# Two pre-norm graph layers: adjacency mixing, then masked eight-head attention

A Trainium2 kernel in Tile, and a series of changes to it. Each change is traced through the code, then its result is given.

The kernel normalises 128 batches of 128 nodes by 512 features, mixes them with `adj` and `L0_gnn_weight`, normalises again, then runs masked eight-head attention, a projection and a third normalisation. The large products use a seven-product block scheme (`PLAN`) on TensorE, accumulating in PSUM banks that VectorE and ScalarE evacuate. Transposes of `h1` and of the attention probabilities across 32-row quarters are done by a round trip through DRAM (`exchange`, `exchange_back`) followed by `nc.vector.transpose`. After some set-up, every step is an event in a heap: `put(t, f, *a)` queues it, and the last loop pops events by time, so the times fix the order in which instructions are issued under `tc.manual_schedule()`. Pools with a few slots per tag hold the tiles in flight, and the last eight batches follow their own tables counted from `TAIL`.

## The reference

~~~python
import numpy as np
import jax
import jax.numpy as jnp
def _softmax(x, axis=-1):
    return jax.nn.softmax(x, axis=axis)
def _gelu(x):
    return jax.nn.gelu(x, approximate=True)
def _silu(x):
    return jax.nn.silu(x)
def _sigmoid(x):
    return jax.nn.sigmoid(x)
def _layernorm(x, axis=-1, eps=1e-5):
    m = jnp.mean(x, axis=axis, keepdims=True)
    v = jnp.var(x, axis=axis, keepdims=True)
    return (x - m) / jnp.sqrt(v + eps)
def _scatter_add(tgt, idx, src, axis=0):
    return tgt.at[idx].add(src)
def _segment_sum(src, seg, n):
    return jax.ops.segment_sum(src, seg, n)
kernel_name = 'mk_adj_preln_d2_adj_512_4bbcff'
def setup_inputs(seed: int = 0):
    np.random.seed(seed)
    _w = jnp.asarray
    def _rec_inputs():
        import jax
        import jax.numpy as jnp
        _gk = jax.random.key(seed)
        x = -0.0003929 + 0.9999 * jax.random.normal(jax.random.fold_in(_gk, 1), (128, 128, 512), jnp.float32)
        _w = (1.0 + jnp.arange(128, dtype=jnp.float32)) ** -0.5
        _w = _w / _w.mean()
        _pij = jnp.clip(0.0625 * _w[:, None] * _w[None, :], 0.0, 1.0)
        _a = jax.random.uniform(jax.random.fold_in(_gk, 2), (128, 128)) < _pij
        _a = jnp.logical_or(_a, jnp.eye(128, dtype=bool))
        _af = _a.astype(jnp.float32)
        _af = _af * jax.random.uniform(jax.random.fold_in(_gk, 3), (128, 128), jnp.float32, 0.05, 1)
        adj = _af
        return x, adj
    x, adj = _rec_inputs()
    def _L0_gnn_setup():
        import jax, jax.numpy as jnp
        import numpy as np
        B, N, D, O = (8, 4096, 512, 512)
        key = jax.random.key(seed)
        k1, k2, k3, k4 = jax.random.split(key, 4)
        x = jax.random.normal(k1, (B, N, D), dtype=jnp.float32)
        adj = jax.random.uniform(k2, (N, N), dtype=jnp.float32)
        weight = jax.random.normal(k3, (D, O), dtype=jnp.float32) * 0.02
        bias = jax.random.normal(k4, (O,), dtype=jnp.float32) * 0.02
        return {'x': x, 'adj': adj, 'weight': weight, 'bias': bias}
    _L0_gnn_all = _L0_gnn_setup()
    _L0_gnn_in = {k: v for k, v in _L0_gnn_all.items() if k in ('weight', 'bias', )}
    del _L0_gnn_all
    def _L1_gnn_setup():
        import jax, jax.numpy as jnp
        import numpy as np
        B, N, D, H = (16, 1025, 512, 8)
        LN_EPS = 1e-05
        def _make_mask(key, n):
            n_proto = n - 1
            adj = jax.random.bernoulli(key, 0.03, (n_proto, n_proto)).astype(jnp.float32)
            adj = jnp.clip(adj + adj.T + jnp.eye(n_proto, dtype=jnp.float32), 0.0, 1.0)
            mask = jnp.zeros((n, n), dtype=jnp.float32)
            mask = mask.at[0, :].set(1.0).at[:, 0].set(1.0)
            mask = mask.at[1:, 1:].set(adj)
            return mask
        key = jax.random.key(seed)
        ks = jax.random.split(key, 7)
        s = 1.0 / np.sqrt(D)
        return {'x': jax.random.normal(ks[0], (B, N, D), dtype=jnp.float32), 'w_qkv': jax.random.uniform(ks[1], (D, 3 * D), dtype=jnp.float32, minval=-s, maxval=s), 'w_proj': jax.random.uniform(ks[2], (D, D), dtype=jnp.float32, minval=-s, maxval=s), 'b_proj': jnp.zeros((D,), dtype=jnp.float32), 'ln_gamma': jnp.ones((D,), dtype=jnp.float32), 'ln_beta': jnp.zeros((D,), dtype=jnp.float32), 'attn_mask': _make_mask(ks[3], N)}
    _L1_gnn_all = _L1_gnn_setup()
    _L1_gnn_in = {k: v for k, v in _L1_gnn_all.items() if k in ('w_qkv', 'w_proj', 'b_proj', 'ln_gamma', 'ln_beta', )}
    del _L1_gnn_all
    return {
        "x": x,
        "adj": adj,
        "L0_gnn_weight": _L0_gnn_in["weight"],
        "L0_gnn_bias": _L0_gnn_in["bias"],
        "L1_gnn_w_qkv": _L1_gnn_in["w_qkv"],
        "L1_gnn_w_proj": _L1_gnn_in["w_proj"],
        "L1_gnn_b_proj": _L1_gnn_in["b_proj"],
        "L1_gnn_ln_gamma": _L1_gnn_in["ln_gamma"],
        "L1_gnn_ln_beta": _L1_gnn_in["ln_beta"],
    }
def reference(x, adj, L0_gnn_weight, L0_gnn_bias, L1_gnn_w_qkv, L1_gnn_w_proj, L1_gnn_b_proj, L1_gnn_ln_gamma, L1_gnn_ln_beta):
    import jax
    import jax.numpy as jnp
    def _L0_gnn_ref(x, adj, weight, bias):
        import jax, jax.numpy as jnp
        import numpy as np
        B, N, D, O = (8, 4096, 512, 512)
        y = jnp.einsum('nm,bmd->bnd', adj, x)
        out = jnp.einsum('bnd,do->bno', y, weight) + bias
        return out
    def _L1_gnn_ref(x, w_qkv, w_proj, b_proj, ln_gamma, ln_beta, attn_mask):
        import jax, jax.numpy as jnp
        import numpy as np
        B, N, D, H = (16, 1025, 512, 8)
        LN_EPS = 1e-05
        def _make_mask(key, n):
            n_proto = n - 1
            adj = jax.random.bernoulli(key, 0.03, (n_proto, n_proto)).astype(jnp.float32)
            adj = jnp.clip(adj + adj.T + jnp.eye(n_proto, dtype=jnp.float32), 0.0, 1.0)
            mask = jnp.zeros((n, n), dtype=jnp.float32)
            mask = mask.at[0, :].set(1.0).at[:, 0].set(1.0)
            mask = mask.at[1:, 1:].set(adj)
            return mask
        b, n, d = x.shape
        hd = d // H
        scale = hd ** (-0.5)
        qkv = (x @ w_qkv).reshape(b, n, 3, H, hd).transpose(2, 0, 3, 1, 4)
        q, k, v = (qkv[0], qkv[1], qkv[2])
        attn = jnp.einsum('bhnd,bhmd->bhnm', q, k) * scale
        attn = jnp.where(attn_mask[None, None] == 0, -jnp.inf, attn)
        attn = jax.nn.softmax(attn, axis=-1)
        o = jnp.einsum('bhnm,bhmd->bhnd', attn, v).transpose(0, 2, 1, 3).reshape(b, n, d)
        o = o @ w_proj + b_proj
        mu = jnp.mean(o, axis=-1, keepdims=True)
        var = jnp.mean(jnp.square(o - mu), axis=-1, keepdims=True)
        ln = (o - mu) * jax.lax.rsqrt(var + LN_EPS) * ln_gamma + ln_beta
        return o + ln
    h = jnp.maximum(_layernorm(x, axis=-1), 0.0)
    x = x + _L0_gnn_ref(h, adj, L0_gnn_weight, L0_gnn_bias)
    h = jnp.maximum(_layernorm(x, axis=-1), 0.0)
    x = x + _L1_gnn_ref(h, L1_gnn_w_qkv, L1_gnn_w_proj, L1_gnn_b_proj, L1_gnn_ln_gamma, L1_gnn_ln_beta, adj)
    return x
~~~

## The kernel

This version passes the check below.

~~~python
import heapq
from contextlib import ExitStack
import concourse.bass as bass
import concourse.tile as tile
from concourse import mybir
from concourse.masks import make_identity
from concourse._compat import with_exitstack
F32 = mybir.dt.float32
AF = mybir.ActivationFunctionType
ALU = mybir.AluOpType
AX = mybir.AxisListType
P = 128
EPS = 1e-5
MASKED = 1e30
@with_exitstack
def kernel_body(
    ctx: ExitStack,
    tc: tile.TileContext,
    x: bass.AP,
    adj: bass.AP,
    w0: bass.AP,
    b0: bass.AP,
    w_qkv: bass.AP,
    w_proj: bass.AP,
    b_proj: bass.AP,
    gamma: bass.AP,
    beta: bass.AP,
    out: bass.AP,
):
    nc = tc.nc
    B, N, D = x.shape
    H = 8
    HD = D // H
    C = D // P
    G = 4
    Q, R = 4, 32
    F = D // 2
    assert N == P and HD * 2 == P and B % G == 0
    scale = HD ** -0.5
    const = ctx.enter_context(tc.tile_pool(name="const", bufs=1))
    work = ctx.enter_context(tc.tile_pool(name="work", bufs=2))
    stat = ctx.enter_context(tc.tile_pool(name="stat", bufs=8))
    dram = ctx.enter_context(tc.tile_pool(name="dram", bufs=3, space=bass.MemoryType.DRAM))
    psum = ctx.enter_context(tc.tile_pool(name="psum", bufs=1, space=bass.MemoryType.PSUM))
    ctx.enter_context(tc.manual_schedule())
    XS = 8
    LATER = []
    X, H0, YT, X1D, H1, H1T, WQ, QKT, V, S, PT, OT, O, X1B, LEFT0, LEFT1, LEFT2 = ({} for _ in range(17))
    def load(i):
        X[i] = work.tile([P, D], F32, name="x", bufs=XS)
        nc.sync.dma_start(out=X[i], in_=x[i])
    for i in range(2):
        load(i)
    adj_sb = const.tile([P, P], F32)
    nc.scalar.dma_start(out=adj_sb, in_=adj)
    w0_sb = const.tile([P, 7, 2, F], F32)
    wp_sb = const.tile([P, 7, 2, F], F32)
    b0_b = const.tile([P, D], F32)
    bp_b = const.tile([P, D], F32)
    gamma_b = const.tile([P, D], F32)
    beta_b = const.tile([P, D], F32)
    def block(w, row, col):
        return w[row * F:(row + 1) * F, col:col + F].rearrange("(c p) o -> p c o", p=P)
    BLOCKS = (0, 4), (5, 3)
    def load_square(w_sb, w, engs):
        for row, places in enumerate(BLOCKS):
            for col, k in enumerate(places):
                engs[row].dma_start(out=w_sb[:, k], in_=block(w, row, col * F))
    def broadcast(eng, t, src):
        eng.dma_start(out=t, in_=src.partition_broadcast(P))
    def combine(eng, b11, b12, b21, b22, t1, t2, t3, t4):
        eng.tensor_tensor(t1, b12, b11, op=ALU.subtract)
        eng.tensor_tensor(t2, b22, t1, op=ALU.subtract)
        eng.tensor_tensor(t3, b22, b12, op=ALU.subtract)
        eng.tensor_tensor(t4, b21, t2, op=ALU.subtract)
    def combine_square(eng, w):
        combine(eng, w[:, 0], w[:, 4], w[:, 5], w[:, 3], w[:, 1], w[:, 2], w[:, 4], w[:, 6])
    load_square(w0_sb, w0, (nc.scalar, nc.sync))
    for i in range(2, 4):
        load(i)
    broadcast(nc.sync, b0_b, b0)
    KINDS = range(3)
    def qkv_block(kind, row, col):
        return block(w_qkv, row, 2 * D + col * F if kind == 2 else col * D + kind * F)
    SUMS = {(kind, k): dram.tile([P, 2, F], F32, name=f"wt{kind}{k}", bufs=1) for kind in KINDS for k in (1, 2, 4, 6)}
    def load_qkv(kind, *names):
        pieces = []
        for name, bufs, shape in names:
            t = work.tile(shape, F32, name=name, bufs=bufs)
            t = t if len(shape) == 2 else t.rearrange("p a b -> p (a b)") if len(shape) == 3 else \
                t.rearrange("p a b c -> p (a b c)")
            pieces += [t[:, n:n + D].rearrange("p (c o) -> p c o", c=2) for n in range(0, t.shape[1], D)]
        for n in range(4):
            nc.sync.dma_start(out=pieces[n], in_=qkv_block(kind, n // 2, n % 2))
        for k, n in enumerate((0, 4, 5, 3, 6, 2, 7)):
            WQ[0, kind, k] = pieces[n]
        return pieces
    def combine_qkv(eng, t, kind, pieces):
        bs, ts = pieces[:4], pieces[4:8]
        for n, (k, first, second) in enumerate(((1, 1, 0), (2, 3, None), (4, 3, 1), (6, 2, None))):
            second = bs[second] if second is not None else ts[n // 2]
            put(t + 1.5 * n, combine_one, eng, SUMS[kind, k], ts[n], bs[first], second)
    def combine_one(eng, d, t, a, b):
        eng.tensor_tensor(t, a, b, op=ALU.subtract)
        nc.sync.dma_start(out=d, in_=t)
    def fetch(g, kind, k):
        t = WQ[g, kind, k] = work.tile([P, 2, F], F32, name="wq", bufs=5)
        plain = {0: (0, 0), 3: (1, 1), 5: (1, 0)}
        nc.sync.dma_start(out=t, in_=qkv_block(kind, *plain[k]) if k in plain else SUMS[kind, k])
    ident = const.tile([P, P], F32)
    make_identity(nc, ident)
    minus_half = const.tile([P, 2], F32)
    nc.vector.memset(minus_half, -0.5)
    adjT = const.tile([P, P], F32)
    maskb = const.tile([P, P], F32)
    def turn_adj():
        def idle(n):
            p = psum.tile([P, P], F32, tag="c0", name="pidle", bufs=1)
            for _ in range(n):
                nc.tensor.matmul(p, lhsT=ident, rhs=ident, start=True, stop=True)
        idle(5)
        pa = psum.tile([P, P], F32, tag="at", name="pa", bufs=4)
        nc.tensor.transpose(pa, adj_sb, ident)
        nc.scalar.copy(adjT, pa)
        idle(8)
    def make_mask():
        edge = const.tile([P, P], F32)
        some = const.tile([P, 1], F32)
        nc.vector.tensor_scalar(edge, adj_sb, 0.0, None, op0=ALU.not_equal)
        nc.vector.tensor_reduce(some, edge, AX.X, ALU.max)
        nc.vector.reciprocal(some, some)
        nc.vector.tensor_scalar(some, some, 0.0, None, op0=ALU.mult)
        nc.vector.tensor_scalar(edge, edge, 1.0, MASKED, op0=ALU.subtract, op1=ALU.mult)
        nc.vector.tensor_scalar(maskb, edge, some, None, op0=ALU.add)
    def stats_of(srcs):
        w = len(srcs)
        mv = stat.tile([P, 2, nc.vector.BN_AGGR_DIM], F32, name="mv")[:, :w]
        for n, src in enumerate(srcs):
            st = stat.tile([P, nc.vector.BN_STATS_DIM], F32, name="st")
            nc.vector.bn_stats(st, src)
            nc.vector.bn_aggr(mv[:, n], st)
        ve = stat.tile([P, 2], F32, name="ve")[:, :w]
        nc.vector.tensor_scalar(ve, mv[:, :, 1], EPS, None, op0=ALU.add)
        rs = stat.tile([P, 2], F32, name="rs")[:, :w]
        nc.gpsimd.tensor_tensor(rs, ve, minus_half[:, :w], op=ALU.pow)
        shift = stat.tile([P, 2], F32, name="shift")[:, :w]
        def shifts():
            for n in range(w):
                nc.vector.tensor_scalar(shift[:, n:n + 1], mv[:, n, 0:1], rs[:, n:n + 1], -1.0, op0=ALU.mult, op1=ALU.mult)
        return shifts, [dict(bias=shift[:, n:n + 1], scale=rs[:, n:n + 1]) for n in range(w)]
    def exchange(t, b, dst=None):
        w = b.shape[2]
        d = dram.tile([P, Q, w], F32, name=f"d{w}")
        nc.sync.dma_start(out=d, in_=b)
        put(t, exchange_back, b if dst is None else dst, d)
    def exchange_back(dst, d):
        for q in range(Q):
            nc.sync.dma_start(out=dst[q * R:(q + 1) * R, :, :],
                              in_=d[:, q, :].rearrange("(n r) w -> r n w", n=Q))
    def left_factors(t, gap, a11, a12, a21, a22, name):
        s1, s2, s3, s4 = (work.tile(list(a11.shape), F32, name=f"{name}{k}", bufs=1) for k in range(4))
        def combine(k, *a):
            put(t + k * gap, lambda: nc.gpsimd.tensor_tensor(*a[:3], op=a[3]))
        combine(0, s1, a21, a22, ALU.add)
        combine(1, s2, s1, a11, ALU.subtract)
        combine(2, s4, a12, s2, ALU.subtract)
        combine(3, s3, a11, a21, ALU.subtract)
        return a11, s1, s2, s4, s3, a12, a22
    PLAN = (("x", "start", 0), ("y", "start", 3), ("x", "start", 1), ("y", "add", 1), ("x", "add", 3),
            ("z", "add", 0), ("x", "start", 2))
    def seven(tags, product, start, results, after):
        banks = {}
        for k, (b, how, n) in enumerate(PLAN):
            t = yield
            first = k in (0, 1, 5)
            if first:
                banks[b] = psum.tile([P, 2, F], F32, tag=tags[b], name="pz" if b == "z" else f"p{tags[b]}",
                                      bufs=4 if b == "z" else 1)
            product(k, banks[b], first, k in (3, 5, 6))
            if how == "start":
                put(t + after[k], start, n, banks[b])
            else:
                put(t + after[k], add, results[n], banks[b])
    def add(c, p):
        nc.vector.tensor_tensor(c, p.rearrange("p a f -> p (a f)")[:, :c.shape[1]] if len(c.shape) == 2 else p, c,
                                op=ALU.add)
    def norm0(j, t):
        pair = 2 * j, 2 * j + 1
        shifts, args = stats_of([X[i] for i in pair])
        put(t + 3, shifts)
        def relu(i, arg):
            h0 = H0[i] = work.tile([P, D], F32, name="h0", bufs=2)
            nc.scalar.activation(h0, X[i], AF.Relu, **arg)
        def bias(x_):
            nc.gpsimd.tensor_tensor(x_, x_, b0_b, op=ALU.add)
        for i, arg in zip(pair, args):
            put(h0_at(i), relu, i, arg)
            put(h0_at(i) + (6 if i < AHEAD else 2), bias, X[i])
    def mix(i, t):
        p = psum.tile([P, C, P], F32, tag="at", name="pmix", bufs=4)
        for c in range(C):
            nc.tensor.matmul(p[:, c, :], lhsT=H0[i][:, c * P:(c + 1) * P], rhs=adjT, start=True, stop=True)
        del H0[i]
        if i % 2 == 0:
            YT[i // 2] = work.tile([P, C, 2, P], F32, name="yT")
        put(t + 1, nc.scalar.copy, YT[i // 2][:, :, i % 2, :], p)
    def pair_left(j, t, gap, src, left, name):
        y = src.pop(j)
        left[j] = left_factors(t, gap, y[:, 0:2, 0, :], y[:, 2:4, 0, :], y[:, 0:2, 1, :], y[:, 2:4, 1, :], name)
    def pair_chain(left, w_sb, tiles, addend, x, y):
        def product(k, p, first, last):
            for c in range(2):
                nc.tensor.matmul(p[:, 0, :], lhsT=left[k][:, c, :], rhs=w_sb[:, k, c, :], start=first and c == 0,
                                 stop=last and c == 1, skip_group_check=True)
        results = [t[:, n * F:(n + 1) * F] for t in tiles for n in range(2)]
        def start(n, p):
            nc.vector.tensor_tensor(results[n], p[:, 0, :], addend[n // 2][:, n % 2 * F:(n % 2 + 1) * F], op=ALU.add)
        return seven({"x": x, "y": y, "z": "at"}, product, start, results, [1.0] * 7)
    def layer0_whole(i, t):
        p = whole(YT, i, lambda row, col: w0_sb[:, BLOCKS[row][col]])
        put(t + 3.6, nc.vector.tensor_tensor, X[i], p, X[i], ALU.add)
    def layer0(j):
        x01 = X[2 * j], X[2 * j + 1]
        return pair_chain(LEFT0.pop(j), w0_sb, x01, x01, "d0", "d1")
    def norm1(j, t):
        pair = 2 * j, 2 * j + 1
        shifts, args = stats_of([X[i] for i in pair])
        put(t + 3, shifts)
        for n, (i, arg) in enumerate(zip(pair, args)):
            put(t + 3 + n, norm1_out, i, t + 3 + n, arg)
    def norm1_out(i, t, arg):
        h1 = H1[i] = work.tile([P, Q, C, R], F32, name="h1", bufs=4)
        nc.scalar.activation(h1.rearrange("p q c r -> p c q r"), X[i].rearrange("p (c q r) -> p c q r", c=C, q=Q),
                             AF.Relu, **arg)
        exchange(t + 4.5, h1.rearrange("p q c r -> p q (c r)"))
        put(t + (1.5 if i >= AHEAD else 0), keep_x1, i)
    def keep_x1(i):
        if i >= AHEAD:
            nc.gpsimd.tensor_tensor(X[i], X[i], beta_b, op=ALU.add)
        X1D[i] = dram.tile([P, D], F32, name="x1d", bufs=20)
        nc.sync.dma_start(out=X1D[i], in_=X.pop(i))
    def flip(i):
        g, j = divmod(i, G)
        if j == 0:
            H1T[g] = work.tile([P, C, G, P], F32, name="h1T")
        nc.vector.transpose(H1T[g][:, :, j, :].rearrange("p c (q r) -> p q c r", q=Q),
                            H1.pop(i))
    def group_left(g, t, gap):
        h = H1T.pop(g)
        LEFT1[g] = left_factors(t, gap, h[:, 0:2, 0:2, :], h[:, 2:4, 0:2, :], h[:, 0:2, 2:4, :], h[:, 2:4, 2:4, :], "hsum")
    def qkv(g, kind):
        if kind == 0:
            QKT[g] = [work.tile([P, 2 * C, 2, P], F32, name="qkT", bufs=3) for _ in range(2)]
        if kind == 2:
            V[g] = [work.tile([P, 2, D], F32, name="v", bufs=3) for _ in range(2)]
            results = [t[:, :, n * F:(n + 1) * F] for t in V[g] for n in range(2)]
        else:
            results = [t[:, n * C + 2 * kind:n * C + 2 * kind + 2].rearrange("p m b n -> p m (b n)")
                       for t in QKT[g] for n in range(2)]
        def product(k, p, first, last):
            left, w = LEFT1[g][k], WQ.pop((g, kind, k))
            for half in range(2):
                for c in range(2):
                    if kind == 2:
                        lhsT, rhs = left[:, c, half, :], w[:, c, :]
                    else:
                        lhsT, rhs = w[:, c, half * P:(half + 1) * P], left[:, c].rearrange("p b n -> p (b n)")
                    nc.tensor.matmul(p[:, half, :], lhsT=lhsT, rhs=rhs, start=first and half == 0 and c == 0,
                                     stop=last and c == 1, skip_group_check=True)
        def start(n, p):
            nc.scalar.copy(results[n], p)
        odd = (3 * g + kind) % 2
        after = [1.9] * 7
        if kind == 2:
            after[1] = 6.2
        return seven({"x": f"c{odd}", "y": f"c{1 - odd}", "z": "at"}, product, start, results, after)
    def scores(i, t):
        g, j = divmod(i, G)
        qk = QKT[g][j // 2]
        ps = [psum.tile([P, C, P], F32, tag="at", name=f"ps{e}", bufs=4) for e in range(2)]
        for c in range(C):
            for e in range(2):
                r = slice(e * HD, (e + 1) * HD)
                nc.tensor.matmul(ps[e][:, c, :], lhsT=qk[r, c, j % 2, :], rhs=qk[r, C + c, j % 2, :],
                                 start=True, stop=True)
        put(t + 1, softmax_mask, i, ps)
    def softmax_mask(i, ps):
        s = late(0) if spare(i) else work.tile([P, Q, H * R], F32, name="s", bufs=2)
        s = s.rearrange("p q (h r) -> p h q r", h=H)
        m4 = maskb.rearrange("p (q r) -> p q r", q=Q).unsqueeze(1).to_broadcast([P, C, Q, R])
        for e in range(2):
            nc.vector.tensor_tensor(s[:, e * C:(e + 1) * C], ps[e].rearrange("p c (q r) -> p c q r", q=Q), m4, op=ALU.add)
        put(softmax_at(i), softmax_max, i, softmax_at(i), s)
    def softmax_max(i, t, s):
        mx = stat.tile([P, H], F32, name="mx")
        nc.vector.tensor_reduce(mx, s, AX.XY, ALU.max)
        put(t + 1.4, softmax_exp, i, t + 1.4, s, mx)
    def spare(i):
        return i > LATE + 2 and i % 2
    def late(n):
        if not LATER:
            t = work.tile([P, C, G, P], F32, name="h1T").rearrange("p (n c) j m -> p n (c j m)", n=2)
            LATER.extend(t[:, n].rearrange("p (q w) -> p q w", q=Q) for n in range(2))
        return LATER[n]
    def softmax_exp(i, t, s, shift):
        nc.scalar.mul(shift, shift, -scale)
        sm = stat.tile([P, H], F32, name="sm")
        def exps(heads):
            for h in heads:
                nc.scalar.activation(s[:, h], s[:, h], AF.Exp, bias=shift[:, h:h + 1], scale=scale,
                                     accum_out=sm[:, h:h + 1])
        exps(range(H // 2))
        put(t + 2, exps, range(H // 2, H))
        put(t + 4.2, softmax_divide, i, t + 4.2, s, sm)
    def softmax_divide(i, t, e, sm):
        nc.vector.reciprocal(sm, sm)
        e = e.rearrange("p h q r -> p q h r")
        nc.gpsimd.tensor_tensor(e, e, sm.unsqueeze(1).unsqueeze(3).to_broadcast([P, Q, H, R]), op=ALU.mult)
        S[i] = late(1) if spare(i) else work.tile([P, Q, H * R], F32, name="sx", bufs=1)
        exchange(max(t + 5, read_at(i)), e.rearrange("p q h r -> p q (h r)"), S[i])
    def flip_probs(i):
        PT[i] = work.tile([P, 2 * C, P], F32, name="pT", bufs=2)
        nc.vector.transpose(PT[i].rearrange("p h (q r) -> p q h r", q=Q),
                            S.pop(i).rearrange("p q (h r) -> p q h r", h=H))
    def attend(i, t):
        v = V[i // G][i % G // 2][:, i % 2, :]
        p = psum.tile([P, C, P], F32, tag="at", name="po", bufs=4)
        for c in range(C):
            for e in range(2):
                h = (2 * c + e) * HD
                nc.tensor.matmul(p[e * HD:(e + 1) * HD, c, :], lhsT=v[:, h:h + HD],
                                 rhs=PT[i][:, e * C + c, :], start=True, stop=True)
        del PT[i]
        if i % 2 == 0:
            OT[i // 2] = work.tile([P, C, 2, P], F32, name="oT")
        put(t + 1.2, nc.scalar.copy, OT[i // 2][:, :, i % 2, :], p)
    def project(j):
        for b in (2 * j, 2 * j + 1):
            O[b] = work.tile([P, D], F32, name="o", bufs=4)
        return pair_chain(LEFT2.pop(j), wp_sb, (O[2 * j], O[2 * j + 1]), (bp_b, bp_b), "d1", "d0")
    def whole(src, i, rhs):
        p = psum.tile([P, 2, F], F32, tag=f"d{i % 2}", name=f"pd{i % 2}", bufs=1)
        y = src[i // 2] if i % 2 == 0 else src.pop(i // 2)
        for c in range(C):
            for col in range(2):
                nc.tensor.matmul(p[:, col, :], lhsT=y[:, c, i % 2, :], rhs=rhs(c // 2, col)[:, c % 2, :],
                                 start=c == 0 and col == 0, stop=c == C - 1, skip_group_check=True)
        return p.rearrange("p a f -> p (a f)")
    def project_whole(i, t):
        p = whole(OT, i, lambda row, col: wp_b12 if (row, col) == (0, 1) else wp_sb[:, BLOCKS[row][col]])
        O[i] = work.tile([P, D], F32, name="o", bufs=4)
        put(t + 3.6, nc.vector.tensor_tensor, O[i], p, bp_b, ALU.add)
    def reload(i):
        X1B[i] = work.tile([P, D], F32, name="x", bufs=XS) if i >= LATE else work.tile([P, D], F32, name="x1b", bufs=2)
        nc.sync.dma_start(out=X1B[i], in_=X1D.pop(i))
    def finish(batches, t):
        shifts, args = stats_of([O[i] for i in batches])
        put(t + 3, shifts)
        for n, (i, arg) in enumerate(zip(batches, args)):
            put(t + 1 + 3 * n, lambda i=i: nc.gpsimd.tensor_tensor(X1B[i], X1B[i], O[i], op=ALU.add))
            put(t + 3 + 3 * n, finish_out, i, t + 3 + 3 * n, arg)
    def finish_out(i, t, arg):
        n = O.pop(i)
        nc.scalar.activation(n, n, AF.Identity, **arg)
        put(t + 1.5, lambda: nc.gpsimd.tensor_tensor(n, n, gamma_b, op=ALU.mult))
        put(t + 3, finish_last, i, n, X1B.pop(i))
    def finish_last(i, n, x1):
        if i < AHEAD:
            nc.gpsimd.tensor_tensor(n, n, beta_b, op=ALU.add)
        nc.gpsimd.tensor_tensor(n, n, x1, op=ALU.add)
        nc.sync.dma_start(out=out[i], in_=n)
    SLOT, SHORT, STEP = 17.8, 9.6, 4.3
    BEGIN, LAST, AHEAD = -3, B - G, 8
    START = BEGIN * SHORT - 38.5
    later, count = [], [0]
    def put(t, f, *a):
        count[0] += 1
        heapq.heappush(later, (t, count[0], f, a))
    def when(i, us):
        return i * SLOT + us if i >= 0 else i * SHORT + us * SHORT / SLOT
    def mix_at(i):
        return START + i * STEP if i < AHEAD else when(i - 10, (11.6, 9.2)[i % 2])
    def h0_at(i):
        if i < AHEAD:
            return mix_at(i) - (4.6 if i else 1.2)
        return when(i - 11 - i % 2, 13.2 if i % 2 else 12)
    def run(make, times):
        c = []
        def step(t, k):
            if k == 0:
                c.append(make())
                next(c[0])
            try:
                c[0].send(t)
            except StopIteration:
                pass
        for k, t in enumerate(times):
            put(t, step, t, k)
    LATE = LAST - G
    AT = {key: [] for key in "asQpD"}
    t, last = when(LATE, 0), ""
    for key in ("aassQQpQpQpQpQppQp" "aassQQpQpQpQpQppQpQQQQQ" "aassQpQppQp" "aassppQp" "QpQppQpppp"
                "aaD" "aaDDD"):
        AT[key].append(t)
        t += dict(a=0.9, s=0.9, Q=1.73, p=0.87, D=3.46)[key]
        t += 0.2 * (key != last and "a" in (key, last) or key != last and "s" in (key, last))
        last = key
    TAIL = when(LATE, 0)
    def scores_at(i):
        return when(i - i % 2, 2 + i % 2) if i < LATE else AT["s"][i - LATE]
    def softmax_at(i):
        if i < LATE:
            return when(i, 0.5) if i % 2 else scores_at(i) + 3
        return TAIL + (5, 13, 26, 35, 58, 63.5, 70.5, 76)[i - LATE]
    def read_at(i):
        if i < LATE:
            return when(i + 1, 9) if i % 2 else 0
        return TAIL + (16, 24, 37, 46, 69, 74.5, 81.5, 87)[i - LATE]
    def flip_at(i):
        if i < LATE:
            return when(i + 1, 15) if i % 2 else when(i + 2, 7.4)
        return TAIL + (27, 29.5, 56, 58, 73, 78.5, 89.3, 91)[i - LATE]
    def attend_at(i):
        return when(i - i % 2 + 4, i % 2) if i < LATE - 4 else AT["a"][i - LATE + 4]
    PAIR = ((5.6, 8.2, 10.8, 12.5, 15.0, 15.9, 18.5), (3.2, 5.8, 8.4, 10.1, 12.7, 13.5, 16.1))
    GROUP = (3.9, 6.5, 9.05, 13.3, 16.75), (1.5, 4.1, 6.7, 11.0, 14.4)
    for i in range(B):
        if i >= 4:
            put(START - 3 + i if i < 6 else mix_at(i - 6) + 10 if i < AHEAD else when(max(i - 13, (i - 16) / 2), 0), load, i)
        put(mix_at(i), mix, i, mix_at(i))
        put(scores_at(i), scores, i, scores_at(i))
        put(flip_at(i), flip_probs, i)
        put(attend_at(i), attend, i, attend_at(i))
    for j in range(B // 2):
        a, b = 2 * j, 2 * j + 1
        i = a - 8
        if a < AHEAD:
            t = mix_at(a) - (8.5 if a else 5)
            put(t, norm0, j, t)
            for n in (a, b):
                t = mix_at(n) + 5.2
                put(t, layer0_whole, n, t)
            t += 4.4
            flips = (t + 11.7, t + 12.7) if a < G else (t + 16, t + 17)
        else:
            t = when(i - 3, 5.2)
            put(t, norm0, j, t)
            t = when(i - 1, 12)
            put(t, pair_left, j, t, 2.5, YT, LEFT0, "ysum")
            run(lambda j=j: layer0(j), [when(i, p) for p in PAIR[0]])
            t = when(i, PAIR[0][6]) + 1.5
            flips = when(i + 2, 7.5), when(i + 2, 9)
        put(t, norm1, j, t)
        put(flips[0], flip, a)
        put(flips[1], flip, b)
        i = a + 5
        t = attend_at(b) + 2
        if b < LAST:
            put(t, pair_left, j, t, 3.4 if i < LATE else 1.5, OT, LEFT2, "osum")
            n = 7 * (a - LATE + 4) // 2
            times = [when(i, p) for p in PAIR[1]] if i < LATE else AT["p"][n:n + 7]
            run(lambda j=j: project(j), times)
            ends = [((a, b), when(i + 1, 1.2) if i < LATE else times[6] + 2.2)]
        else:
            ends = []
            for n in (a, b):
                t = AT["D"][n - LAST]
                put(t, project_whole, n, t)
                ends.append(((n,), t + 4.6))
        for batches, t in ends:
            for n in batches:
                put(t - 7 + 3 * (n % 2), reload, n)
            put(t, finish, batches, t)
    steps = []
    for g in range(B // G):
        i = g * G - 3
        t, gap = (START + 36.2, 1.4) if g == 0 else (when(i - 1, 13), 4) if i < LATE else (TAIL + 9.8, 2.2)
        put(t, group_left, g, t, gap)
        times = sorted(when(i + n, p) for n in range(G) for p in GROUP[(i + n) % 2] + ((13.1,) if n == 0 else ()))
        if i + G > LATE:
            n = sum(t < TAIL for t in times)
            times[n:] = AT["Q"][:5] if g == LATE // G else AT["Q"][5:]
        for kind in KINDS:
            run(lambda g=g, kind=kind: qkv(g, kind), times[7 * kind:7 * kind + 7])
        steps += [(t, g, n // 7, n % 7) for n, t in enumerate(times)]
    for n, (t, *a) in enumerate(steps):
        if a[0]:
            put(steps[n - 4][0] + 0.1, fetch, *a)
    put(START - 6, turn_adj)
    put(when(-2, 2), make_mask)
    for kind, (t, tiles) in enumerate((
            (START + 25, (("sx", 1, [P, Q, H * R]), ("pT", 2, [P, 2 * C, P]), ("s", 2, [P, Q, H * R]), ("v", 3, [P, 2, D]))),
            (START + 37, (("pT", 2, [P, 2 * C, P]), ("s", 2, [P, Q, H * R])) + (("o", 4, [P, D]),) * 4),
            (START + 48, (("oT", 2, [P, C, 2, P]),) * 2 + (("x1b", 2, [P, D]),) * 2 + (("qkT", 3, [P, 2 * C, 2, P]),)))):
        put(t - 12, lambda kind=kind, t=t, tiles=tiles: combine_qkv(nc.vector, t, kind, load_qkv(kind, *tiles)))
    put(when(-2, 9), combine_square, nc.gpsimd, w0_sb)
    put(START + 8, broadcast, nc.sync, beta_b, beta)
    put(when(0, 12), load_square, wp_sb, w_proj, (nc.sync, nc.sync))
    put(when(1, 3), broadcast, nc.sync, bp_b, b_proj)
    put(when(1, 4), broadcast, nc.sync, gamma_b, gamma)
    put(when(2, 12), combine_square, nc.gpsimd, wp_sb)
    wp_b12 = w0_sb[:, 1]
    put(when(LATE - 1, 6), nc.sync.dma_start, wp_b12, block(w_proj, 0, F))
    while later:
        t, _, f, a = heapq.heappop(later)
        f(*a)
_INS = ["x", "adj", "L0_gnn_weight", "L0_gnn_bias", "L1_gnn_w_qkv", "L1_gnn_w_proj", "L1_gnn_b_proj",
        "L1_gnn_ln_gamma", "L1_gnn_ln_beta"]
_OUTS = [((128, 128, 512), "float32")]
def kernel(**inputs):
    import numpy as _np
    import concourse.bacc as _bacc
    import concourse.tile as _tile
    from concourse import mybir as _mybir
    from concourse.bass_utils import run_bass_kernel_spmd as _run
    nc = _bacc.Bacc("TRN2", target_bir_lowering=False, num_devices=1)
    arrays, args = {}, []
    for name in _INS:
        a = _np.ascontiguousarray(inputs[name])
        arrays[f"in_{name}_dram"] = a
        args.append(nc.dram_tensor(f"in_{name}_dram", a.shape, _mybir.dt.from_np(a.dtype), kind="ExternalInput").ap())
    for i, (shape, dtype) in enumerate(_OUTS):
        dt = _mybir.dt.from_np(_np.dtype(dtype))
        args.append(nc.dram_tensor(f"out_{i}_dram", shape, dt, kind="ExternalOutput").ap())
    with _tile.TileContext(nc) as tc:
        kernel_body(tc, *args)
    r = _run(nc, [arrays], core_ids=[0])
    got = tuple(r.results[0][f"out_{i}_dram"] for i in range(len(_OUTS)))
    return got[0]
~~~

## The check

Each version is built for the chip and then run in the instruction-level simulator with its race detector on. The run must end, and the outputs must be finite and agree with the reference within bounds. A version can fail by a data race (a PSUM bank conflict among them), a semaphore race, a deadlock, NaN or inf, wrong values, a read of memory that it has not written, or a refusal by the build. The simulator fills memory that was never written with NaN and refuses most reads of bytes that still belong to an earlier tile. Tile gives a tile its slot at its first write; tiles of one tag take their slots in the order in which the code first writes them, while other ready work may be reordered; a deadlock over slots is found when the kernel is built.

## Change 1, to the kernel above

~~~diff
--- before.py
+++ after.py
@@ -148,11 +148,11 @@
             for n in range(w):
                 nc.vector.tensor_scalar(shift[:, n:n + 1], mv[:, n, 0:1], rs[:, n:n + 1], -1.0, op0=ALU.mult, op1=ALU.mult)
         return shifts, [dict(bias=shift[:, n:n + 1], scale=rs[:, n:n + 1]) for n in range(w)]
-    def exchange(t, b, dst=None):
+    def exchange(t, t_back, b, dst=None):
         w = b.shape[2]
         d = dram.tile([P, Q, w], F32, name=f"d{w}")
-        nc.sync.dma_start(out=d, in_=b)
-        put(t, exchange_back, b if dst is None else dst, d)
+        put(t, nc.sync.dma_start, d, b)
+        put(t_back, exchange_back, b if dst is None else dst, d)
     def exchange_back(dst, d):
         for q in range(Q):
             nc.sync.dma_start(out=dst[q * R:(q + 1) * R, :, :],
@@ -232,13 +232,14 @@
         h1 = H1[i] = work.tile([P, Q, C, R], F32, name="h1", bufs=4)
         nc.scalar.activation(h1.rearrange("p q c r -> p c q r"), X[i].rearrange("p (c q r) -> p c q r", c=C, q=Q),
                              AF.Relu, **arg)
-        exchange(t + 4.5, h1.rearrange("p q c r -> p q (c r)"))
-        put(t + (1.5 if i >= AHEAD else 0), keep_x1, i)
-    def keep_x1(i):
+        exchange(t + 1.2, t + 4.5, h1.rearrange("p q c r -> p q (c r)"))
+        t += 1.5 if i >= AHEAD else 0
+        put(t, keep_x1, i, t)
+    def keep_x1(i, t):
         if i >= AHEAD:
             nc.gpsimd.tensor_tensor(X[i], X[i], beta_b, op=ALU.add)
         X1D[i] = dram.tile([P, D], F32, name="x1d", bufs=20)
-        nc.sync.dma_start(out=X1D[i], in_=X.pop(i))
+        put(t + (2 if i >= AHEAD else 0), nc.sync.dma_start, X1D[i], X.pop(i))
     def flip(i):
         g, j = divmod(i, G)
         if j == 0:
@@ -317,7 +318,7 @@
         e = e.rearrange("p h q r -> p q h r")
         nc.gpsimd.tensor_tensor(e, e, sm.unsqueeze(1).unsqueeze(3).to_broadcast([P, Q, H, R]), op=ALU.mult)
         S[i] = late(1) if spare(i) else work.tile([P, Q, H * R], F32, name="sx", bufs=1)
-        exchange(max(t + 5, read_at(i)), e.rearrange("p q h r -> p q (h r)"), S[i])
+        exchange(t + 2.2, max(t + 5, read_at(i)), e.rearrange("p q h r -> p q (h r)"), S[i])
     def flip_probs(i):
         PT[i] = work.tile([P, 2 * C, P], F32, name="pT", bufs=2)
         nc.vector.transpose(PT[i].rearrange("p h (q r) -> p q h r", q=Q),
@@ -363,12 +364,12 @@
         n = O.pop(i)
         nc.scalar.activation(n, n, AF.Identity, **arg)
         put(t + 1.5, lambda: nc.gpsimd.tensor_tensor(n, n, gamma_b, op=ALU.mult))
-        put(t + 3, finish_last, i, n, X1B.pop(i))
-    def finish_last(i, n, x1):
+        put(t + 3, finish_last, i, t + 3, n, X1B.pop(i))
+    def finish_last(i, t, n, x1):
         if i < AHEAD:
             nc.gpsimd.tensor_tensor(n, n, beta_b, op=ALU.add)
         nc.gpsimd.tensor_tensor(n, n, x1, op=ALU.add)
-        nc.sync.dma_start(out=out[i], in_=n)
+        put(t + (5 if i < LATE else 1.5), nc.sync.dma_start, out[i], n)
     SLOT, SHORT, STEP = 17.8, 9.6, 4.3
     BEGIN, LAST, AHEAD = -3, B - G, 8
     START = BEGIN * SHORT - 38.5
~~~

The change issues the stores of `exchange`, `keep_x1` and `finish_last` as separate `put` events, in most cases later than the instruction that produces their data. Two things are to be checked: whether each store from a `late(0)` tile is issued before a later batch's `softmax_mask` writes that tile, and whether each store from an `x`, `h1` or `o` tile precedes the next use of its slot.

`spare` holds for batches 123, 125 and 127, and `late(0)` gives all three the same half of one `h1T` tile. Counted from `TAIL`, `softmax_at(125)` is 63.5, so `softmax_divide` runs at 69.1 and its deferred store at 71.3. `scores` of 127 runs at 69.42 and `softmax_mask` at 70.42. That write lands in the half before the store of 125 is issued; the store therefore reads 127's masked scores, whose `AF.Exp` follows only at 77.4.

`S[125]` thus holds -1e30 at masked keys. `attend` sums these against `v`, `project_whole` passes values of about that size into `O[125]`, and `bn_stats`, called through `finish`, needs their squares, far above the fp32 limit of 3.4e38. Its statistics become non-finite.

The other stores keep their order. For even `a` in steady state, the `x` store at `when(a - 8, 26.5)` precedes `load` of `a + 8` at `when(a - 5, 0)`; the `h1` store stands 3.3 before `exchange_back`; the `o` stores end 42.4 before the slot's next write.

Verdict: it produces NaN or inf.

Result: the version produced NaN or inf.

~~~text
NonfiniteError: st_22207 has 256 nonfinite elements, 33.33333333333333%
~~~

## Change 2, to the kernel above

This one passes the check and is taken as given; a later change starts from it.

~~~diff
--- before.py
+++ after.py
@@ -148,11 +148,11 @@
             for n in range(w):
                 nc.vector.tensor_scalar(shift[:, n:n + 1], mv[:, n, 0:1], rs[:, n:n + 1], -1.0, op0=ALU.mult, op1=ALU.mult)
         return shifts, [dict(bias=shift[:, n:n + 1], scale=rs[:, n:n + 1]) for n in range(w)]
-    def exchange(t, b, dst=None):
+    def exchange(t, t_back, b, dst=None):
         w = b.shape[2]
         d = dram.tile([P, Q, w], F32, name=f"d{w}")
-        nc.sync.dma_start(out=d, in_=b)
-        put(t, exchange_back, b if dst is None else dst, d)
+        put(t, nc.sync.dma_start, d, b)
+        put(t_back, exchange_back, b if dst is None else dst, d)
     def exchange_back(dst, d):
         for q in range(Q):
             nc.sync.dma_start(out=dst[q * R:(q + 1) * R, :, :],
@@ -232,13 +232,14 @@
         h1 = H1[i] = work.tile([P, Q, C, R], F32, name="h1", bufs=4)
         nc.scalar.activation(h1.rearrange("p q c r -> p c q r"), X[i].rearrange("p (c q r) -> p c q r", c=C, q=Q),
                              AF.Relu, **arg)
-        exchange(t + 4.5, h1.rearrange("p q c r -> p q (c r)"))
-        put(t + (1.5 if i >= AHEAD else 0), keep_x1, i)
-    def keep_x1(i):
+        exchange(t + 1.2, t + 4.5, h1.rearrange("p q c r -> p q (c r)"))
+        t += 1.5 if i >= AHEAD else 0
+        put(t, keep_x1, i, t)
+    def keep_x1(i, t):
         if i >= AHEAD:
             nc.gpsimd.tensor_tensor(X[i], X[i], beta_b, op=ALU.add)
         X1D[i] = dram.tile([P, D], F32, name="x1d", bufs=20)
-        nc.sync.dma_start(out=X1D[i], in_=X.pop(i))
+        put(t + (2 if i >= AHEAD else 0), nc.sync.dma_start, X1D[i], X.pop(i))
     def flip(i):
         g, j = divmod(i, G)
         if j == 0:
@@ -285,7 +286,7 @@
                                  start=True, stop=True)
         put(t + 1, softmax_mask, i, ps)
     def softmax_mask(i, ps):
-        s = late(0) if spare(i) else work.tile([P, Q, H * R], F32, name="s", bufs=2)
+        s = late((i - LATE - 1) // 2 * (i > LATE + 3)) if spare(i) else work.tile([P, Q, H * R], F32, name="s", bufs=2)
         s = s.rearrange("p q (h r) -> p h q r", h=H)
         m4 = maskb.rearrange("p (q r) -> p q r", q=Q).unsqueeze(1).to_broadcast([P, C, Q, R])
         for e in range(2):
@@ -301,6 +302,8 @@
         if not LATER:
             t = work.tile([P, C, G, P], F32, name="h1T").rearrange("p (n c) j m -> p n (c j m)", n=2)
             LATER.extend(t[:, n].rearrange("p (q w) -> p q w", q=Q) for n in range(2))
+        if n > 1 and len(LATER) == 2:
+            LATER.extend(work.tile([P, C, 2, P], F32, name="yT").rearrange("p c j m -> p c (j m)") for _ in range(2))
         return LATER[n]
     def softmax_exp(i, t, s, shift):
         nc.scalar.mul(shift, shift, -scale)
@@ -316,8 +319,8 @@
         nc.vector.reciprocal(sm, sm)
         e = e.rearrange("p h q r -> p q h r")
         nc.gpsimd.tensor_tensor(e, e, sm.unsqueeze(1).unsqueeze(3).to_broadcast([P, Q, H, R]), op=ALU.mult)
-        S[i] = late(1) if spare(i) else work.tile([P, Q, H * R], F32, name="sx", bufs=1)
-        exchange(max(t + 5, read_at(i)), e.rearrange("p q h r -> p q (h r)"), S[i])
+        S[i] = late((i - LATE - 1) // 2 % 2) if spare(i) else work.tile([P, Q, H * R], F32, name="sx", bufs=1)
+        exchange(t + 2.2, max(t + 5, read_at(i)), e.rearrange("p q h r -> p q (h r)"), S[i])
     def flip_probs(i):
         PT[i] = work.tile([P, 2 * C, P], F32, name="pT", bufs=2)
         nc.vector.transpose(PT[i].rearrange("p h (q r) -> p q h r", q=Q),
@@ -363,12 +366,12 @@
         n = O.pop(i)
         nc.scalar.activation(n, n, AF.Identity, **arg)
         put(t + 1.5, lambda: nc.gpsimd.tensor_tensor(n, n, gamma_b, op=ALU.mult))
-        put(t + 3, finish_last, i, n, X1B.pop(i))
-    def finish_last(i, n, x1):
+        put(t + 3, finish_last, i, t + 3, n, X1B.pop(i))
+    def finish_last(i, t, n, x1):
         if i < AHEAD:
             nc.gpsimd.tensor_tensor(n, n, beta_b, op=ALU.add)
         nc.gpsimd.tensor_tensor(n, n, x1, op=ALU.add)
-        nc.sync.dma_start(out=out[i], in_=n)
+        put(t + (5 if i < LATE else 1.5), nc.sync.dma_start, out[i], n)
     SLOT, SHORT, STEP = 17.8, 9.6, 4.3
     BEGIN, LAST, AHEAD = -3, B - G, 8
     START = BEGIN * SHORT - 38.5
~~~

## Change 3, to the kernel above

~~~diff
--- before.py
+++ after.py
@@ -303,7 +303,6 @@
             LATER.extend(t[:, n].rearrange("p (q w) -> p q w", q=Q) for n in range(2))
         return LATER[n]
     def softmax_exp(i, t, s, shift):
-        nc.scalar.mul(shift, shift, -scale)
         sm = stat.tile([P, H], F32, name="sm")
         def exps(heads):
             for h in heads:
~~~

The change removes the multiplication of `shift` by `-scale`, so `softmax_exp` passes the row maximum itself as the bias of `AF.Exp`. Two things are to be checked: whether the bias is one constant per row and head that `softmax_divide` cancels through `sm`, and whether `scale * s + shift` stays in a range where the exponentials and `sm` are finite and `sm` is nonzero.

`tensor_reduce(mx, s, AX.XY, ALU.max)` writes one value per row and head. The activation of head `h` reads it as `shift[:, h:h + 1]` and sums into `sm[:, h:h + 1]`; `softmax_divide` multiplies the same head by the reciprocal of that sum. The bias multiplies numerator and sum by one common factor, which cancels. ScalarE now reads VectorE's `mx` directly, and this tracked read after write is ordered by a generated semaphore.

The exponent is `0.125 * s` plus the row maximum, so at most 1.125 times that maximum. After normalisation and ReLU the mean square of an input is about one half; weights within 1/sqrt(512) have variance 1/1536, so entries of q and k have variance about 1/6 and a score over 64 of them deviates by about 1.33. Overflow near 88 would need a score near 78.

Every row keeps its diagonal edge, so the maximum is a real score of a few units. Masked entries come near -1.25e29 and give zero, while the maximum's own term keeps `sm` positive and finite.

Verdict: it passes the check.

Result: the version passed the check.

## Change 4, on top of change 2

~~~diff
--- before.py
+++ after.py
@@ -366,8 +366,8 @@
         n = O.pop(i)
         nc.scalar.activation(n, n, AF.Identity, **arg)
         put(t + 1.5, lambda: nc.gpsimd.tensor_tensor(n, n, gamma_b, op=ALU.mult))
-        put(t + 3, finish_last, i, t + 3, n, X1B.pop(i))
-    def finish_last(i, t, n, x1):
+        put(t + 3, finish_last, i, n, X1B.pop(i))
+    def finish_last(i, n, x1):
         if i < AHEAD:
             nc.gpsimd.tensor_tensor(n, n, beta_b, op=ALU.add)
         nc.gpsimd.tensor_tensor(n, n, x1, op=ALU.add)
~~~

The change drops the parameter `t` from `finish_last` and from the `put` that schedules it, while the body still uses `t` to time the store to `out[i]`. Two things are to be checked: whether the name `t` inside `finish_last` resolves to the time of the event being run, and whether the store from `n` is issued before its `o` slot is written again.

`finish_last` has no parameter `t` and assigns none, so the name is a free variable that resolves in `kernel_body`, which does assign `t`. The assignment in force is `t, _, f, a = heapq.heappop(later)`, made directly before `f(*a)`. `finish_last` is reached only through that loop, from `put(t + 3, finish_last, i, n, X1B.pop(i))`, where `t` is `finish_out`'s own parameter. The popped time is therefore the very number that the version it starts from passed as an argument.

The store thus keeps its time, 5 or 1.5 later. The `o` tag has 4 slots, two pairs' worth. In steady state a pair's second store stands at `when(a + 6, 15.2)`, and the pair four batches on first writes at `when(a + 9, 4.2)`, 42.4 later.

At the end, counted from `TAIL`, pair 120 stores at 83.69 and 86.69, and `O[124]` is first written at 91.74. Pair 122 stores at 94.97 and 97.97, ahead of `O[126]` at 101.06 and `O[127]` at 104.52. Each store is issued before its slot is written again.

Verdict: it passes the check.

Result: the version passed the check.

## Change 5, on top of change 3

~~~diff
--- before.py
+++ after.py
@@ -130,7 +130,7 @@
         nc.vector.tensor_reduce(some, edge, AX.X, ALU.max)
         nc.vector.reciprocal(some, some)
         nc.vector.tensor_scalar(some, some, 0.0, None, op0=ALU.mult)
-        nc.vector.tensor_scalar(edge, edge, 1.0, MASKED, op0=ALU.subtract, op1=ALU.mult)
+        nc.vector.tensor_scalar(edge, edge, 1.0, -MASKED, op0=ALU.subtract, op1=ALU.mult)
         nc.vector.tensor_scalar(maskb, edge, some, None, op0=ALU.add)
     def stats_of(srcs):
         w = len(srcs)
@@ -229,7 +229,7 @@
         for n, (i, arg) in enumerate(zip(pair, args)):
             put(t + 3 + n, norm1_out, i, t + 3 + n, arg)
     def norm1_out(i, t, arg):
-        h1 = H1[i] = work.tile([P, Q, C, R], F32, name="h1", bufs=4)
+        h1 = H1[i] = work.tile([P, Q, C, R], F32, name="h1")
         nc.scalar.activation(h1.rearrange("p q c r -> p c q r"), X[i].rearrange("p (c q r) -> p c q r", c=C, q=Q),
                              AF.Relu, **arg)
         exchange(t + 4.5, h1.rearrange("p q c r -> p q (c r)"))
@@ -293,10 +293,10 @@
         put(softmax_at(i), softmax_max, i, softmax_at(i), s)
     def softmax_max(i, t, s):
         mx = stat.tile([P, H], F32, name="mx")
-        nc.vector.tensor_reduce(mx, s, AX.XY, ALU.max)
+        nc.vector.tensor_reduce(mx, s, AX.XY, ALU.min)
         put(t + 1.4, softmax_exp, i, t + 1.4, s, mx)
     def spare(i):
-        return i > LATE + 2 and i % 2
+        return i > LATE and i % 2
     def late(n):
         if not LATER:
             t = work.tile([P, C, G, P], F32, name="h1T").rearrange("p (n c) j m -> p n (c j m)", n=2)
@@ -306,7 +306,7 @@
         sm = stat.tile([P, H], F32, name="sm")
         def exps(heads):
             for h in heads:
-                nc.scalar.activation(s[:, h], s[:, h], AF.Exp, bias=shift[:, h:h + 1], scale=scale,
+                nc.scalar.activation(s[:, h], s[:, h], AF.Exp, bias=shift[:, h:h + 1], scale=-1.0,
                                      accum_out=sm[:, h:h + 1])
         exps(range(H // 2))
         put(t + 2, exps, range(H // 2, H))
~~~

The change negates `MASKED` in `make_mask`, takes the row minimum, sets the `AF.Exp` scale to `-1.0`, gives `h1` the pool's default slots and widens `spare`. Two things are to be checked: whether the exponent equals the scaled score up to a constant per row and head, given what `softmax_mask` stores, and whether two `h1` slots suffice for the order of `norm1_out` and `flip`.

`softmax_mask` stores the plain score plus `maskb`, now +1e30 at masked entries. The version it starts from passes the row statistic unscaled, so the exponent is the row minimum minus the score. Masked entries give zero and nothing overflows, but the score has factor -1 where 0.125 is due: wrong weights, visible only once values are computed.

`h1` now has the 2 slots of `work`. Counted from `START`, `norm1_out` of batches 0 and 1 runs at 16.9 and 17.9 and takes both. `norm1_out` of batch 2 runs at 25.5, while `flip` of batch 0, the last reader of the first slot, runs at 25.6, and `flip` of batch 1 at 26.6.

Verdict: it deadlocks.

Result: the version deadlocked.

~~~text
DeadlockException: Deadlock detected!
Tile h1_560 (needed by I-561, InstActivation from kernel.py::233) is waiting for a slot of tag 'h1' (without tag= or offset=, a tile's tag is its name) of pool 'work' (bufs=2); all of that tag's slots are held by h1_456, h1_464.
If the tiles on a line above must be live at the same time, raise bufs= for their tag or give some of them another tag.
  line 524, in kernel: with _tile.TileContext(nc) as tc:
~~~

## Change 6, to the kernel above

~~~diff
--- before.py
+++ after.py
@@ -293,10 +293,10 @@
         put(softmax_at(i), softmax_max, i, softmax_at(i), s)
     def softmax_max(i, t, s):
         mx = stat.tile([P, H], F32, name="mx")
-        nc.vector.tensor_reduce(mx, s, AX.XY, ALU.max)
+        nc.vector.tensor_reduce(mx, s, AX.XY, ALU.min)
         put(t + 1.4, softmax_exp, i, t + 1.4, s, mx)
     def spare(i):
-        return i > LATE + 2 and i % 2
+        return i > LATE and i % 2
     def late(n):
         if not LATER:
             t = work.tile([P, C, G, P], F32, name="h1T").rearrange("p (n c) j m -> p n (c j m)", n=2)
~~~

The change makes `softmax_max` reduce with `ALU.min` in place of `ALU.max`, and widens `spare` to include batch `LATE + 1`. Two things are to be checked: whether the `shift` made from that minimum keeps every exponential in `softmax_exp` finite for rows with masked entries, and whether the `h1T` slot behind `late` is free, and its halves not shared by overlapping batches, from that earlier batch on.

With `ALU.min`, a row with masked entries has minimum -1e30, and `shift` becomes +1.25e29. Every unmasked exponential would be infinite. That is a fault in values, which only a run of a built kernel could show.

`spare` now includes batch 121, whose `softmax_mask` stands at `TAIL` + 4.1 and first writes the tile behind `late(0)`, a third one of tag `h1T`, which has 2 slots. `H1T[30]` and `H1T[31]` hold them. `qkv(30, 2)` still has to read views of the first: product 5 at 11.13 and product 6 at 13.73. The products of `qkv(31, ...)` follow those on TensorE, so the second slot is freed later still.

Product 6 accumulates into bank `x` and must wait for the `add` of product 4, which reads that bank on VectorE at 10.43. VectorE's queue is strict FIFO (the Trainium skill, "PSUM — Partial Sum Buffer"), and that `add` stands behind the write of batch 121. The write waits for the slot, the slot for product 6, product 6 for the `add`, the `add` for the write. The build meets this circle before any exponential.

Verdict: it deadlocks.

Result: the version deadlocked.

~~~text
DeadlockException: Deadlock detected!
Tile h1T_21336 (needed by I-21337, InstTensorTensor from kernel.py::292) is waiting for a slot of tag 'h1T' (without tag= or offset=, a tile's tag is its name) of pool 'work' (bufs=2); all of that tag's slots are held by h1T_20409, h1T_21074.
If the tiles on a line above must be live at the same time, raise bufs= for their tag or give some of them another tag.
  line 525, in kernel: with _tile.TileContext(nc) as tc:
~~~

## Change 7, to the kernel above

~~~diff
--- before.py
+++ after.py
@@ -307,7 +307,7 @@
         sm = stat.tile([P, H], F32, name="sm")
         def exps(heads):
             for h in heads:
-                nc.scalar.activation(s[:, h], s[:, h], AF.Exp, bias=shift[:, h:h + 1], scale=scale,
+                nc.scalar.activation(s[:, h], s[:, h], AF.Exp, bias=shift[:, h:h + 1], scale=-1.0,
                                      accum_out=sm[:, h:h + 1])
         exps(range(H // 2))
         put(t + 2, exps, range(H // 2, H))
~~~

The change sets the scale of the `AF.Exp` activation in `softmax_exp` to `-1.0` in place of `scale`, with the bias, `softmax_mask` and `make_mask` left alone. Two things are to be checked: whether the exponent equals the scaled score up to a constant per row and head, and whether entries that carry the `MASKED` offset from `maskb` yield zero and leave `sm` finite.

An activation computes its function of scale times input plus bias (the Trainium skill, "ScalarE: Activation LUTs"). The input is the plain score plus `maskb`, and the bias is `-scale` times the row maximum, with `scale` = 0.125. The exponent is now the negated score minus an eighth of the maximum. The bias is one constant per row and head, but the score has factor -1 where 0.125 is due, so the weights would rank the keys in reverse.

`make_mask` gives an entry without an edge (0 - 1) times `MASKED`, which is -1e30, and adding a score of a few units leaves it there. Times -1.0 it becomes +1e30, far above the 88 or so at which an fp32 exponential overflows. Nearly all entries of `adj` are zero, so most of a head turns to infinity, and `accum_out` makes `sm` infinite too.

This shows at the first head of the first batch, in the output of `AF.Exp` in `s`, before `softmax_divide` forms infinity times zero and before the reversed weights can be compared with the reference.

Verdict: it produces NaN or inf.

Result: the version produced NaN or inf.

~~~text
NonfiniteError: dt.float32@s_752_set:[[1024, 128], [256, 4], [1, 32]]_acted has 15230 nonfinite elements, 92.95654296875%
~~~
